# A change to a kernel

A Trainium2 kernel in Tile for eight cores. Each change is traced through the code before it is run; then its result is given, and at the end why.

## The inputs

From the reference program:

~~~python
kernel_name = 'mk_conv_seq_d1_conv_nchw512_aa349c'
_drawn_inputs = setup_float32
def setup_float32(seed: int = 0):
    np.random.seed(seed)
    _w = jnp.asarray
    def _rec_inputs():
        import jax
        import jax.numpy as jnp
        _gk = jax.random.key(0)
        x = -0.000125 + 0.9999 * jax.random.normal(jax.random.fold_in(_gk, 1), (4, 512, 128, 128), jnp.float32)
        return x
    x = _rec_inputs()
    def _L0_conv_setup():
        import jax, jax.numpy as jnp
        import numpy as np
        DIM = 512
        NB = 8
        BS = DIM // NB
        MODES = (64, 33)
        LAM = 0.01
        B, H, W = (4, 128, 128)
        def _complex_linear(zr, zi, wr, wi, br, bi):
            yr = jnp.einsum('bhwni,nij->bhwnj', zr, wr) - jnp.einsum('bhwni,nij->bhwnj', zi, wi) + br
            yi = jnp.einsum('bhwni,nij->bhwnj', zr, wi) + jnp.einsum('bhwni,nij->bhwnj', zi, wr) + bi
            return (yr, yi)
        def _softshrink(y, lam):
            return jnp.sign(y) * jnp.maximum(jnp.abs(y) - lam, 0.0)
        key = jax.random.key(0)
        ks = jax.random.split(key, 10)
        f32 = jnp.float32
        return {'x': jax.random.normal(ks[0], (B, DIM, H, W), dtype=f32), 'w1_real': jax.random.normal(ks[1], (NB, BS, BS), dtype=f32) * 0.02, 'w1_imag': jax.random.normal(ks[2], (NB, BS, BS), dtype=f32) * 0.02, 'b1_real': jax.random.normal(ks[3], (NB, BS), dtype=f32) * 0.02, 'b1_imag': jax.random.normal(ks[4], (NB, BS), dtype=f32) * 0.02, 'w2_real': jax.random.normal(ks[5], (NB, BS, BS), dtype=f32) * 0.02, 'w2_imag': jax.random.normal(ks[6], (NB, BS, BS), dtype=f32) * 0.02, 'b2_real': jax.random.normal(ks[7], (NB, BS), dtype=f32) * 0.02, 'b2_imag': jax.random.normal(ks[8], (NB, BS), dtype=f32) * 0.02, 'fuse_w': jax.random.normal(ks[9], (DIM, DIM), dtype=f32) * 0.02}
    _L0_conv_all = _L0_conv_setup()
    _L0_conv_in = {k: v for k, v in _L0_conv_all.items() if k in ('w1_real', 'w1_imag', 'b1_real', 'b1_imag', 'w2_real', 'w2_imag', 'b2_real', 'b2_imag', 'fuse_w', )}
    del _L0_conv_all
    return {
        "x": x,
        "L0_conv_w1_real": _L0_conv_in["w1_real"],
        "L0_conv_w1_imag": _L0_conv_in["w1_imag"],
        "L0_conv_b1_real": _L0_conv_in["b1_real"],
        "L0_conv_b1_imag": _L0_conv_in["b1_imag"],
        "L0_conv_w2_real": _L0_conv_in["w2_real"],
        "L0_conv_w2_imag": _L0_conv_in["w2_imag"],
        "L0_conv_b2_real": _L0_conv_in["b2_real"],
        "L0_conv_b2_imag": _L0_conv_in["b2_imag"],
        "L0_conv_fuse_w": _L0_conv_in["fuse_w"],
    }
def setup_float32(seed=0):
    import zlib
    import numpy as np
    out = dict(_drawn_inputs(seed))
    spreads = {}
    factors = {'L0_conv_w1_real': 8.0,
     'L0_conv_w1_imag': 8.0,
     'L0_conv_b1_real': 8.0,
     'L0_conv_b1_imag': 8.0,
     'L0_conv_w2_real': 8.0,
     'L0_conv_w2_imag': 8.0,
     'L0_conv_b2_real': 8.0,
     'L0_conv_b2_imag': 8.0}
    for name, (base, spread) in spreads.items():
        noise = np.random.default_rng([zlib.crc32(name.encode()), seed]).standard_normal(out[name].shape)
        drawn = base * np.exp(spread * noise) if base else spread * noise
        out[name] = jnp.asarray(drawn.astype(out[name].dtype))
    for name, factor in factors.items():
        out[name] = (out[name] * factor).astype(out[name].dtype)
    return out
def setup_inputs():
    return {k: jnp.asarray(v).astype(jnp.bfloat16) for k, v in setup_float32(0).items()}
~~~

## The kernel

This version passes the check below.

~~~python
from contextlib import ExitStack
import numpy as np
import ml_dtypes
from concourse import bass, mybir
from concourse.libnrt import PhysicalAddress, get_dma_mask_from_physical, logical_to_physical_core_id
ET = mybir.EngineType
ACT = mybir.ActivationFunctionType
ALU = mybir.AluOpType
BF = mybir.dt.bfloat16
F32 = mybir.dt.float32
GROUP = [list(range(8))]
LAM = 0.01
KW, KH = 33, 64
KWP = 5
def input_shard_spec():
    blk = (("core_a", "core_b", "hbm"), None, None)
    bias = (("core_a", "core_b", "hbm"), None)
    return {
        "L0_conv_w1_real": blk, "L0_conv_w1_imag": blk, "L0_conv_w2_real": blk, "L0_conv_w2_imag": blk,
        "L0_conv_b1_real": bias, "L0_conv_b1_imag": bias, "L0_conv_b2_real": bias, "L0_conv_b2_imag": bias,
    }
def _tables():
    n = np.arange(128)
    s = 1.0 / np.sqrt(128.0)
    th = 2 * np.pi * np.outer(n, np.arange(KH)) / 128
    tw = 2 * np.pi * np.outer(n, np.arange(KW)) / 128
    fh = np.concatenate([np.cos(th), -np.sin(th)], 1) * s
    fh2 = np.concatenate([np.concatenate([fh[p::2], fh[p::2]], 0) for p in (0, 1)], 1)
    fw = np.concatenate([np.cos(tw), np.sin(tw)], 1) * s
    ident = np.eye(128)
    c, i = np.cos(th).T * s, np.sin(th).T * s
    gri = np.concatenate([np.concatenate([c, -i], 0), np.concatenate([i, c], 0)], 1)
    gir = np.concatenate([np.concatenate([-i, c], 0), np.concatenate([c, i], 0)], 1)
    iw = np.zeros((128, 128))
    for kw in range(KW):
        a = (1.0 if kw == 0 else 2.0) * s
        iw[2 * kw] = a * np.cos(tw[:, kw])
        iw[2 * kw + 1] = -a * np.sin(tw[:, kw])
    return np.concatenate([fh2, fw, ident, gri, gir, iw], 1).astype(ml_dtypes.bfloat16)
def _phys(arm, rank):
    return logical_to_physical_core_id(arm.logical - arm.logical % 8 + rank, arm.node_id_4)
def kernel(tc, ins, outs):
    nc = tc.nc
    out = outs[0]
    x = ins["x"]
    tab_d = nc.inline_tensor(_tables(), name="tab")
    pid = nc.partition_id()
    with ExitStack() as es:
        pool = lambda name, bufs, **k: es.enter_context(tc.tile_pool(name=name, bufs=bufs, **k))
        const = pool("const", 1)
        p_t1 = pool("t1", 1)
        p_ck = pool("ck", 2)
        p_ex = pool("ex", 1)
        p_mine = pool("mine", 4)
        ps_a = pool("psa", 4, space=bass.MemoryType.PSUM)
        ps_o = pool("pso", 2, space=bass.MemoryType.PSUM)
        ps_f = pool("psf", 1, space=bass.MemoryType.PSUM)
        tab = const.tile([128, tab_d.shape[1]], BF, name="tabs")
        fh, cw, sw, ident = tab[:, 0:256], tab[:, 256:289], tab[:, 289:322], tab[:, 322:450]
        gri, gir, iw = tab[:, 450:706], tab[:, 706:962], tab[0:80, 962:1090]
        xa = const.tile([128, 32, 2, 128], BF, name="xa")
        xs_t = [const.tile([128, 4, 2048], BF, name=f"xs{i}") for i in range(2)]
        stage = const.tile([128, 2048], BF, name="stage")
        NS = 3
        slots_t = [const.tile([128, 7, 1024], BF, name=f"slots{i}") for i in range(NS)]
        dr_t = [const.tile([128, 8, KWP * KH], BF, name=f"dr{i}") for i in range(2)]
        gd_t = [const.tile([80, 16, 512], BF, name=f"gd{i}") for i in range(2)]
        def load_xa(b, n=1):
            w = 32 // n
            for g in range(n):
                for half in range(2):
                    nc.sync.dma_start(
                        out=xa[64 * half:64 * half + 64, w * g:w * g + w, :, :].rearrange("p c r w -> p c (r w)"),
                        in_=x[b, bass.ds(pid * 64 + 32 * half + w * g, w), :, :].rearrange("c (p r) w -> p c (r w)", r=2))
        def load_xs(b):
            for ct in range(0, 4, 2):
                nc.sync.dma_start(
                    out=xs_t[b % 2][:, ct:ct + 2, :],
                    in_=x[b, 128 * ct:128 * ct + 256, bass.ds(pid * 16, 16), :].rearrange("(t c) h w -> c t (h w)", t=2))
        def piece(kind, b, p, skip0):
            buf = xa if kind == "xa" else xs_t[b % 2]
            if kind == "xa":
                nc.vector.memset(buf[:, 8 * p:8 * p + 8, 0, 0:1], 0.0)
            else:
                nc.vector.memset(buf[:, p, 0:1], 0.0)
            def go(rank):
                if kind == "xa":
                    for half in range(2):
                        c0 = rank * 64 + 32 * half + 8 * p
                        nc.sync.dma_start(
                            out=buf[64 * half:64 * half + 64, 8 * p:8 * p + 8, :, :].rearrange("p c r w -> p c (r w)"),
                            in_=x[b, bass.ds(c0, 8), :, :].rearrange("c (p r) w -> p c (r w)", r=2))
                else:
                    nc.sync.dma_start(
                        out=buf[:, p, :], in_=x[b, 128 * p:128 * p + 128, bass.ds(rank * 16, 16), :].rearrange("c h w -> c (h w)"))
            if skip0:
                for arm in tc.SwitchCoreId([ET.SP], n=128):
                    if arm.logical % 8:
                        go(arm.logical % 8)
            else:
                go(pid)
        feeds = []
        def feed_credit(kind, b):
            f = len(feeds)
            feeds.append((kind, b))
            buf = xa if kind == "xa" else xs_t[b % 2]
            first = 4 if kind == "xa" else 1
            for arm in tc.SwitchCoreId([ET.Pool], n=128):
                if arm.logical % 8 == 0:
                    masks = [get_dma_mask_from_physical(int(arm) % 128, _phys(arm, k)) for k in range(first, first + 4)]
                    total = sum(bin(m).count("1") for m in masks)
                    for i, m in enumerate(masks):
                        pa = PhysicalAddress.from_phys(_phys(arm, first + i), node_id=arm.node_id_4)
                        cc.remote_sem_update(s_fcredit[f], pid=pa.pnc, routing_id=pa.rid, release=[buf[:]] if i == 0 else [],
                                             dma_engine_mask=m, local_sem=l_fcredit)
                    cc.wait_inc(l_fcredit, total, block_collective=True)
        def feed():
            f = len(feeds) - 1
            kind, b = feeds[f]
            buf = xa if kind == "xa" else xs_t[b % 2]
            first = 4 if kind == "xa" else 1
            for arm in tc.SwitchCoreId([ET.Pool, ET.SP], n=128):
                rank = arm.logical % 8
                here, root = int(arm) % 128, _phys(arm, 0)
                q = rank - first
                if rank == 0:
                    total = sum(bin(get_dma_mask_from_physical(_phys(arm, k), here)).count("1") for k in range(first, first + 4))
                    cc.wait_inc(s_feed[f], total, acquire=[buf[:]])
                    continue
                mine = 0 <= q < 4
                if mine:
                    if kind == "xa":
                        for half in range(2):
                            c0 = 32 * half + 8 * q
                            nc.sync.dma_start(
                                out=stage[64 * half:64 * half + 64, :].rearrange("p (c f) -> p c f", c=8),
                                in_=x[b, c0:c0 + 8, :, :].rearrange("c (p r) w -> p c (r w)", r=2))
                    else:
                        nc.sync.dma_start(out=stage[:], in_=x[b, 128 * q:128 * q + 128, 0:16, :].rearrange("c h w -> c (h w)"))
                if mine:
                    mask = get_dma_mask_from_physical(here, root)
                    back = get_dma_mask_from_physical(root, here)
                    cc.wait_inc(s_fcredit[f], bin(back).count("1"), block_collective=True)
                    pa = PhysicalAddress.from_phys(root, node_id=arm.node_id_4)
                    src = stage[:].rearrange("p (c r w) -> p c r w", c=8, r=2) if kind == "xa" else stage[:]
                    dst = buf[:, 8 * q:8 * q + 8, :, :] if kind == "xa" else buf[:, q, :]
                    cc.remote_dma(dst, src, remote_sem=s_feed[f], pid=pa.pnc, routing_id=pa.rid, dma_engine_mask=mask, local_sem=l_feed[f])
        def feed_settle():
            f = len(feeds) - 1
            first = 4 if feeds[f][0] == "xa" else 1
            for arm in tc.SwitchCoreId([ET.Pool], n=128):
                if 0 <= arm.logical % 8 - first < 4:
                    mask = get_dma_mask_from_physical(int(arm) % 128, _phys(arm, 0))
                    cc.wait_inc(l_feed[f], bin(mask).count("1"), acquire_for_writing=[stage[:]], block_collective=True)
        flip = [0]
        def evict(o, i):
            flip[0] ^= 1
            if flip[0]:
                nc.scalar.copy(out=o, in_=i)
            else:
                nc.vector.tensor_copy(o, i)
        es.enter_context(tc.manual_schedule(engines={ET.PE, ET.Activation, ET.DVE, ET.SP, ET.Pool}))
        cc = es.enter_context(tc.collective(
            replica_groups=GROUP, shared_outs=[t[:] for t in slots_t + dr_t + gd_t + xs_t + [xa]], sems=8 * NS + 25))
        left = list(cc.sems)
        take = lambda n: [left.pop(0) for _ in range(n)]
        s_data = [take(7) for _ in range(NS)]
        s_credit, s_x1, s_x2 = take(NS), take(4), take(4)
        l_data, l_x, s_feed, s_fcredit = take(4), take(2), take(3), take(3)
        l_credit, l_fcredit = take(1)[0], take(1)[0]
        l_feed = take(3)
        BL = nc.gpsimd.remote_dma_broadcast_local_sem_inc
        open_x = []
        def settle_x():
            while open_x:
                sem, src = open_x.pop()
                cc.wait_inc(sem, BL, acquire_for_writing=[src], block_collective=True)
        warm = const.tile([128, 1], F32, name="warm")
        nc.vector.memset(warm[:], 0.0)
        nc.scalar.activation(warm[:], warm[:], ACT.Gelu)
        nc.sync.dma_start(out=tab[:, 0:256], in_=tab_d[:, 0:256])
        load_xa(0, 4)
        nc.sync.dma_start(out=tab[:, 256:1090], in_=tab_d[:, 256:1090])
        w1 = const.tile([128, 128], BF, name="w1")
        w2 = const.tile([128, 128], BF, name="w2")
        bb = const.tile([128, 2], BF, name="bb")
        for w, r, i in ((w1, "L0_conv_w1_real", "L0_conv_w1_imag"), (w2, "L0_conv_w2_real", "L0_conv_w2_imag")):
            nc.gpsimd.dma_start(out=w[0:64, 0:64], in_=ins[r][0, :, :])
            nc.gpsimd.dma_start(out=w[64:128, 64:128], in_=ins[r][0, :, :])
            nc.gpsimd.dma_start(out=w[0:64, 64:128], in_=ins[i][0, :, :])
            nc.gpsimd.dma_start(out=w[64:128, 0:64], in_=ins[i][0, :, :])
        for col, r, i in ((0, "L0_conv_b1_real", "L0_conv_b1_imag"), (1, "L0_conv_b2_real", "L0_conv_b2_imag")):
            nc.gpsimd.dma_start(out=bb[0:64, col:col + 1], in_=ins[r][0, :].unsqueeze(1))
            nc.gpsimd.dma_start(out=bb[64:128, col:col + 1], in_=ins[i][0, :].unsqueeze(1))
        fwt = [p_mine.tile([128, 2, 512], BF, name="mine") for _ in range(2)]
        for t in range(2):
            nc.sync.dma_start(out=fwt[t][:], in_=ins["L0_conv_fuse_w"][256 * t:256 * t + 256, :].rearrange("(t p) c -> p t c", p=128))
        dd = const.tile([128, 8 * KWP, KH], BF, name="dd")
        nc.gpsimd.memset(dd[:], 0.0)
        b1 = const.tile([128, 1], F32, name="b1")
        b2p = const.tile([128, 1], F32, name="b2p")
        b2m = const.tile([128, 1], F32, name="b2m")
        wt = const.tile([128, 4, 512], BF, name="wt")
        wn = const.tile([128, 2, 4, 512], BF, name="wn")
        def prep_small():
            for w in (w1, w2):
                nc.vector.tensor_scalar(out=w[64:128, 0:64], in0=w[64:128, 0:64], scalar1=-1.0, scalar2=None, op0=ALU.mult)
            nc.vector.tensor_copy(b1[:], bb[:, 0:1])
            nc.vector.tensor_scalar(out=b2p[:], in0=bb[:, 1:2], scalar1=-LAM, scalar2=None, op0=ALU.add)
            nc.vector.tensor_scalar(out=b2m[:], in0=bb[:, 1:2], scalar1=LAM, scalar2=None, op0=ALU.add)
        def prep_fuse(ct):
            sl = slice(128 * ct, 128 * ct + 128)
            ps = ps_a.tile([128, 512], F32, name="ps")
            for ot in range(4):
                o = slice(128 * ot, 128 * ot + 128)
                nc.tensor.matmul(ps[:, o], lhsT=fwt[ot // 2][:, ot % 2, sl], rhs=ident, start=True, stop=True)
            nc.scalar.copy(out=wn[:, 0, ct, :], in_=ps[:])
            nc.vector.tensor_copy(wt[:, ct, :], ps[:])
            nc.vector.tensor_tensor(out=wt[:, ct, sl], in0=ps[:, sl], in1=ident, op=ALU.add)
            if ct % 2:
                two = slice(ct - 1, ct + 1)
                nc.sync.dma_start(out=wn[64:128, 1, two, :], in_=wn[0:64, 0, two, :])
                nc.sync.dma_start(out=wn[0:64, 1, two, :], in_=wn[64:128, 0, two, :])
        def s1(b):
            t1 = p_t1.tile([128, KH, 3, 64], BF, name="t1")
            def neg(q):
                nc.vector.tensor_scalar(out=t1[:, :, 2, 8 * q:8 * q + 8], in0=t1[:, :, 0, 8 * q:8 * q + 8], scalar1=-1.0, scalar2=None, op0=ALU.mult)
                nc.vector.tensor_scalar(out=t1[:, :, 2, 32 + 8 * q:40 + 8 * q], in0=t1[:, :, 0, 32 + 8 * q:40 + 8 * q], scalar1=-1.0, scalar2=None, op0=ALU.mult)
            def step(g):
                pa = [ps_a.tile([128, 4, 2, KH], F32, name="ps") for _ in range(2)]
                for j in range(4):
                    for r in range(2):
                        for half in range(2):
                            p = slice(64 * half, 64 * half + 64)
                            nc.tensor.matmul(pa[half][:, j, :, :], lhsT=xa[p, 4 * g + j, r, :], rhs=fh[p, 128 * r:128 * r + 128], start=r == 0, stop=r == 1)
                for half in range(2):
                    c = slice(32 * half + 4 * g, 32 * half + 4 * g + 4)
                    evict(t1[:, :, 0:2, c].rearrange("w k r c -> w r k c"), pa[half][:].rearrange("w c r k -> w r k c"))
                if g % 2:
                    neg(g // 2)
            return t1, [lambda g=g: step(g) for g in range(8)]
        def s2_mlp(b, t1):
            zs, hs = {}, {}
            def s2(g):
                ps = ps_a.tile([128, 8, KW], F32, name="ps")
                z = p_ck.tile([128, 8, KW], BF, name="z", bufs=4)
                for j in range(8):
                    kh = 8 * g + j
                    nc.tensor.matmul(ps[:, j, :], lhsT=t1[:, kh, 0:2, :], rhs=cw, start=True, stop=False)
                    nc.tensor.matmul(ps[:, j, :], lhsT=t1[:, kh, 1:3, :], rhs=sw, start=False, stop=True)
                nc.scalar.copy(out=z[:], in_=ps[:])
                zs[g] = z
            def l1(g):
                ps = ps_a.tile([128, 8, KW], F32, name="ps")
                h = p_ck.tile([128, 8, KW], BF, name="h", bufs=2)
                nc.tensor.matmul(ps[:], lhsT=w1[:], rhs=zs[g][:], start=True, stop=True)
                nc.scalar.activation(h[:], ps[:], ACT.Gelu, bias=b1[:], scale=1.0)
                hs[g] = h
            def l2(g):
                h = hs.pop(g)
                ps = ps_a.tile([128, 8, KW], F32, name="ps")
                r1 = p_ck.tile([128, 8, KW], BF, name="r1", bufs=2)
                r2 = p_ck.tile([128, 8, KW], BF, name="r2", bufs=3)
                nc.tensor.matmul(ps[:], lhsT=w2[:], rhs=h[:], start=True, stop=True)
                nc.scalar.activation(r1[:], ps[:], ACT.Relu, bias=b2p[:], scale=1.0)
                nc.vector.tensor_scalar(out=r2[:], in0=ps[:], scalar1=b2m[:], scalar2=0.0, op0=ALU.add, op1=ALU.min)
                hs["r", g] = r1, r2
            def diff(g):
                r1, r2 = hs["r", g]
                nc.vector.tensor_tensor(out=r2[:], in0=r2[:], in1=zs.pop(g)[:], op=ALU.subtract)
            def total(g):
                r1, r2 = hs.pop(("r", g))
                nc.vector.tensor_tensor(out=dd[:, 0:KW, 8 * g:8 * g + 8].rearrange("c w h -> c h w"), in0=r1[:], in1=r2[:], op=ALU.add)
            def step(i):
                if i < 8:
                    s2(i)
                if 0 <= i - 1 < 8:
                    l1(i - 1)
                if 0 <= i - 2 < 8:
                    l2(i - 2)
                if 0 <= i - 3 < 8:
                    total(i - 3)
                if 0 <= i - 2 < 8:
                    diff(i - 2)
                if i == 9:
                    total(7)
            return [lambda i=i: step(i) for i in range(10)]
        def exchange1(b):
            dr = dr_t[b % 2]
            settle_x()
            inc = cc.remote_dma_broadcast_einops(
                dr[:], dd[:].rearrange("p (s k) h -> p s (k h)", s=8), remote_sem=s_x1[b], rearrange="R p S f -> S p R f", local_sem=l_x[0])
            open_x.append((l_x[0], dd[:]))
            cc.wait_inc(s_x1[b], inc, acquire=[dr[:]])
        def fuse(b):
            st = {}
            def fstep(k):
                dr = dr_t[b % 2]
                if k == 0:
                    st["gs"] = p_ex.tile([128, KWP * 2, 512], BF, name="gs")
                two = k + 1 < KWP
                px = ps_f.tile([128, 512], F32, name="px")
                py = ps_f.tile([128, 512], F32, name="py")
                lo, hi = slice(0, 64), slice(64, 128)
                for R in range(8):
                    s0, s1_ = slice(k * KH, k * KH + KH), slice((k + 1) * KH, (k + 2) * KH)
                    f = dict(start=R == 0, stop=R == 7)
                    nc.tensor.matmul(px[lo, :], lhsT=dr[lo, R, s0], rhs=wn[lo, R % 2, R // 2, :], **f)
                    nc.tensor.matmul(py[hi, :], lhsT=dr[hi, R, s0], rhs=wn[hi, 1 - R % 2, R // 2, :], **f)
                    if two:
                        nc.tensor.matmul(px[hi, :], lhsT=dr[lo, R, s1_], rhs=wn[lo, R % 2, R // 2, :], **f)
                        nc.tensor.matmul(py[lo, :], lhsT=dr[hi, R, s1_], rhs=wn[hi, 1 - R % 2, R // 2, :], **f)
                f0 = p_ck.tile([128, 512], BF, name="f0")
                nc.scalar.copy(out=f0[lo, :], in_=px[lo, :])
                nc.vector.tensor_copy(f0[hi, :], py[hi, :])
                st[k] = (f0, gri)
                if two:
                    f1 = p_ck.tile([128, 512], BF, name="f1")
                    nc.scalar.copy(out=f1[lo, :], in_=py[lo, :])
                    nc.vector.tensor_copy(f1[hi, :], px[hi, :])
                    st[k + 1] = (f1, gir)
            def gstep(k):
                f, tb = st[k]
                for ri in range(2):
                    ps = ps_a.tile([128, 512], F32, name="ps")
                    nc.tensor.matmul(ps[:], lhsT=tb[:, 128 * ri:128 * ri + 128], rhs=f[:], start=True, stop=True)
                    evict(st["gs"][:, 2 * k + ri, :], ps[:])
            def send():
                gd = gd_t[b % 2]
                settle_x()
                inc = cc.remote_dma_broadcast_einops(
                    gd[:], st["gs"][:], remote_sem=s_x2[b], rearrange="R (S a) j o -> S (R j) a o", local_sem=l_x[1])
                open_x.append((l_x[1], st["gs"][:]))
                cc.wait_inc(s_x2[b], inc, acquire=[gd[:]])
            F = lambda k: (lambda: fstep(k))
            G = lambda *ks: (lambda: [gstep(k) for k in ks])
            return [F(0), F(2), G(0, 1), F(4), G(2, 3), G(4), send]
        def emit(b):
            st = {}
            def dense(i):
                ot, ch = i // 4, i % 4
                o = slice(128 * ot, 128 * ot + 128)
                ps = ps_o.tile([128, 512], F32, name="po")
                for ct in range(4):
                    nc.tensor.matmul(ps[:], lhsT=wt[:, ct, o], rhs=xs_t[b % 2][:, ct, 512 * ch:512 * ch + 512], start=ct == 0, stop=False)
                st[i] = ps
            def fin(i):
                ot, ch = i // 4, i % 4
                o = slice(128 * ot, 128 * ot + 128)
                gd = gd_t[b % 2]
                if ch % 2 == 0:
                    st["m"] = p_mine.tile([128, 1024], BF, name="mine")
                mine = st["m"]
                ps = st.pop(i)
                for r in range(4):
                    nc.tensor.matmul(ps[:, 128 * r:128 * r + 128], lhsT=gd[:, 4 * ch + r, o], rhs=iw, start=False, stop=r == 3)
                evict(mine[:, 512 * (ch % 2):512 * (ch % 2) + 512], ps[:])
                if ch % 2:
                    gather(b, ot, ch // 2, mine)
            def step(i):
                if i + 1 < 16:
                    dense(i + 1)
                fin(i)
            return [lambda: dense(0)] + [lambda i=i: step(i) for i in range(16)]
        turn = [0]
        LAG = 2
        mines = []
        def gather(b, ot, hf, mine):
            n = turn[0]
            turn[0] += 1
            mines.append(mine)
            slots, data, credit = slots_t[n % NS], s_data[n % NS], s_credit[n % NS]
            for arm in tc.SwitchCoreId([ET.Pool, ET.SP], n=128):
                rank = arm.logical % 8
                here, root = int(arm) % 128, _phys(arm, 0)
                if rank == 0:
                    masks = [get_dma_mask_from_physical(here, _phys(arm, k)) for k in range(1, 8)]
                    if n >= NS:
                        if n > NS:
                            cc.wait_inc(l_credit, sum(bin(m).count("1") for m in masks), block_collective=True)
                        for k in range(1, 8):
                            pa = PhysicalAddress.from_phys(_phys(arm, k), node_id=arm.node_id_4)
                            cc.remote_sem_update(credit, pid=pa.pnc, routing_id=pa.rid, release=[slots[:]] if k == 1 else [],
                                                 dma_engine_mask=masks[k - 1], local_sem=l_credit)
                        if n == 31:
                            cc.wait_inc(l_credit, sum(bin(m).count("1") for m in masks), block_collective=True)
                    for k in range(1, 8):
                        got = bin(get_dma_mask_from_physical(_phys(arm, k), here)).count("1")
                        cc.wait_inc(data[k - 1], got, acquire=[slots[:, k - 1, :]])
                    for k in range(8):
                        h0 = 16 * k + 8 * hf
                        nc.sync.dma_start(
                            out=out[b, 128 * ot:128 * ot + 128, h0:h0 + 8, :].rearrange("c h w -> c (h w)"),
                            in_=mine[:] if k == 0 else slots[:, k - 1, :])
                else:
                    mask = get_dma_mask_from_physical(here, root)
                    if n >= NS:
                        back = get_dma_mask_from_physical(root, here)
                        cc.wait_inc(credit, bin(back).count("1"), block_collective=True)
                    if n >= LAG:
                        cc.wait_inc(l_data[(n - LAG) % 4], bin(mask).count("1"), acquire_for_writing=[mines[n - LAG][:]], block_collective=True)
                    pa = PhysicalAddress.from_phys(root, node_id=arm.node_id_4)
                    cc.remote_dma(slots[:, rank - 1, :], mine[:], remote_sem=data[rank - 1], pid=pa.pnc, routing_id=pa.rid, dma_engine_mask=mask,
                                  local_sem=l_data[n % 4])
                    if n == 31:
                        for m in (n - 1, n):
                            cc.wait_inc(l_data[m % 4], bin(mask).count("1"), acquire_for_writing=[mines[m][:]], block_collective=True)
        run = lambda fs: [f() for f in fs]
        def merge(*lists):
            at = sorted((((i + 0.5) / len(l), n, i) for n, l in enumerate(lists) for i in range(len(l))))
            return [lists[n][i] for _, n, i in at]
        def pieces(kind, b, skip0):
            return [lambda p=p: piece(kind, b, p, skip0) for p in range(4)]
        t1, st = s1(0)
        run(st)
        prep_small()
        load_xa(1)
        load_xs(0)
        mid = s2_mlp(0, t1)
        run(mid[0:4])
        for ct, f in enumerate(mid[4:8]):
            f()
            prep_fuse(ct)
        run(mid[8:])
        exchange1(0)
        run(pieces("xs", 1, False))
        t1, st = s1(1)
        run(st[0:3])
        run(fuse(0))
        run(st[3:])
        run(pieces("xa", 2, False))
        e = emit(0)
        e[0]()
        e = e[1:]
        for b in range(4):
            if b < 3:
                mid = s2_mlp(b + 1, t1)
                run(mid[0:3])
                ld = pieces("xs", b + 1, True) if b > 0 else []
                run(merge(e[0:6], mid[3:], ld))
                exchange1(b + 1)
                if b > 0:
                    feed_settle()
                    feed_credit("xs", b + 1)
                if b < 2:
                    t1, st = s1(b + 2)
                    run(merge(e[6:9], st))
                else:
                    run(e[6:9])
                if b > 0:
                    feed()
                ld = pieces("xa", 3, True) if b == 0 else []
                run(merge(e[9:13], fuse(b + 1), ld))
                if b == 0:
                    feed_credit("xa", 3)
                run(e[13:14])
                if b == 0:
                    feed()
                run(e[14:15])
                e1 = emit(b + 1)
                e1[0]()
                run(e[15:])
                e = e1[1:]
            else:
                run(e)
        feed_settle()
        settle_x()
~~~

## The check

Each version is built for the chip and then run in the instruction-level simulator with its race detector on. The run must end, and the outputs must be finite and agree with the reference within bounds. A version can fail by a data race, a semaphore race, a deadlock, NaN or inf, wrong values, a read of memory that it has not written, or a refusal by the build. The simulator fills memory that was never written with NaN and refuses most reads of bytes that still belong to an earlier tile. Tile gives a tile its slot at its first write; tiles of one tag take their slots in the order in which the code first writes them, while other ready work may be reordered; a deadlock over slots is found when the kernel is built. The race detector takes semaphore waits and drains, with what follows from them, as order. Queue order serves between TensorE's matmuls and transposes, except in the row-tile case below; on another engine it does not order a compute instruction's write after an earlier compute instruction's read, whatever the distance. It also counts as data races, when nothing orders them, two engines on one PSUM bank and 32-partition quadrant, reads included; two matmuls from different row tiles of one tiling mode into one bank and quadrant; and two Pool instructions in which different Q7 cores both read or both write the same 16 partitions, the cores being counted from each operand's start partition. A wait on an engine's compute instruction covers its earlier compute instructions. Most reads of SBUF or PSUM bytes last written under another tensor's name are refused, padding included.

## Change 1, to the kernel above

~~~diff
--- before.py
+++ after.py
@@ -34,8 +34,8 @@
     iw = np.zeros((128, 128))
     for kw in range(KW):
         a = (1.0 if kw == 0 else 2.0) * s
-        iw[2 * kw] = a * np.cos(tw[:, kw])
-        iw[2 * kw + 1] = -a * np.sin(tw[:, kw])
+        iw[10 + 2 * kw] = a * np.cos(tw[:, kw])
+        iw[11 + 2 * kw] = -a * np.sin(tw[:, kw])
     return np.concatenate([fh2, fw, ident, gri, gir, iw], 1).astype(ml_dtypes.bfloat16)
 def _phys(arm, rank):
     return logical_to_physical_core_id(arm.logical - arm.logical % 8 + rank, arm.node_id_4)
@@ -197,6 +197,8 @@
             nc.sync.dma_start(out=fwt[t][:], in_=ins["L0_conv_fuse_w"][256 * t:256 * t + 256, :].rearrange("(t p) c -> p t c", p=128))
         dd = const.tile([128, 8 * KWP, KH], BF, name="dd")
         nc.gpsimd.memset(dd[:], 0.0)
+        for g in gd_t:
+            nc.gpsimd.memset(g[0:10, :, :], 0.0)
         b1 = const.tile([128, 1], F32, name="b1")
         b2p = const.tile([128, 1], F32, name="b2p")
         b2m = const.tile([128, 1], F32, name="b2m")
@@ -270,7 +272,7 @@
                 nc.vector.tensor_tensor(out=r2[:], in0=r2[:], in1=zs.pop(g)[:], op=ALU.subtract)
             def total(g):
                 r1, r2 = hs.pop(("r", g))
-                nc.vector.tensor_tensor(out=dd[:, 0:KW, 8 * g:8 * g + 8].rearrange("c w h -> c h w"), in0=r1[:], in1=r2[:], op=ALU.add)
+                nc.vector.tensor_tensor(out=dd[:, KWP:KWP + KW, 8 * g:8 * g + 8].rearrange("c w h -> c h w"), in0=r1[:], in1=r2[:], op=ALU.add)
             def step(i):
                 if i < 8:
                     s2(i)
@@ -328,10 +330,12 @@
             def send():
                 gd = gd_t[b % 2]
                 settle_x()
-                inc = cc.remote_dma_broadcast_einops(
-                    gd[:], st["gs"][:], remote_sem=s_x2[b], rearrange="R (S a) j o -> S (R j) a o", local_sem=l_x[1])
-                open_x.append((l_x[1], st["gs"][:]))
-                cc.wait_inc(s_x2[b], inc, acquire=[gd[:]])
+                for arm in tc.SwitchCoreId([ET.Pool], n=128):
+                    if arm.logical % 8:
+                        cc.remote_dma_broadcast_einops(
+                            gd[:], st["gs"][:], remote_sem=s_x2[b], rearrange="R (S a) j o -> S (R j) a o", local_sem=l_x[1])
+                        cc.wait_inc(l_x[1], BL, acquire_for_writing=[st["gs"][:]], block_collective=True)
+                cc.wait_inc(s_x2[b], 14, acquire=[gd[:]])
             F = lambda k: (lambda: fstep(k))
             G = lambda *ks: (lambda: [gstep(k) for k in ks])
             return [F(0), F(2), G(0, 1), F(4), G(2, 3), G(4), send]
~~~

### Trace

1. The diff, hunk by hunk.
 - `_tables`: the `iw` rows move from 2kw, 2kw+1 to 10+2kw, 11+2kw.
 - After `nc.gpsimd.memset(dd[:], 0.0)`: two Pool memsets of `g[0:10, :, :]`, one for each tile of `gd_t`.
 - `total`: the written columns of `dd` move from 0:33 to 5:38.
 - `send`: the broadcast sits in a Pool switch that logical rank 0 skips. Its local wait on `l_x[1]` follows at once, `open_x` no longer receives `gs`, and the wait on `s_x2[b]` becomes the literal 14.

2. Index check of `iw`. The last kw is 32, giving rows 74 and 75. The table has 128 rows and the kernel takes `tab[0:80, 962:1090]`, so nothing is cut. Rows 0..9 and 76..79 are zero.

3. Index check of `dd`, shape [128, 40, 64]. `KWP:KWP + KW` is 5:38, 33 columns, the same width as `r1` and `r2`. `exchange1` splits 40 columns as 8 groups of 5. Rank 0 gets 0..4, all zero from the memset. Rank 1 gets kw 0..4, rank 4 gets kw 15..19, and rank 7 gets kw 30..32 plus columns 38, 39, which stay zero. Every column has a writer.

4. Row mapping at the receiver. `"R (S a) j o -> S (R j) a o"` puts source R's j at row 10R+j, with j = 2k+ri. With kw = 5(R-1)+k, the row is 10+2kw+ri. For R=1, k=0 it is 10; for R=4, k=2 (kw 17) it is 44; for R=7, k=2 (kw 32) it is 74 and 75. All match the shifted `iw`. `gstep` picks `gri` or `gir` by local k, so the shift by one whole core leaves the parity of k alone. The values are preserved.

5. Are rows 0..9 of `gd` defined? `fin` uses `lhsT=gd[:, 4 * ch + r, o]` over all 80 rows, and no source now writes rows 0..9. The memset covers 10 partitions, 16 x 512 elements, in both tiles, and remote writes land only on rows 10..79, so the zeros last for all four batches. Zero times a zero `iw` row gives zero.

6. Is the memset ordered with what surrounds it? It is an SBUF write, which the Trainium skill's GPSIMD page lists among the engine's operations. Both memsets and that of `dd` start at partition 0, so the same Q7 cores own the same partitions. A fast peer could broadcast before the memset ends, but its rows are 10 and up: disjoint bytes. The PE read depends on the memset through the tile and on the acquire after it. The tiles are shared outs, and `xa` and `xs` already take local memsets.

7. Does 14 equal the increments that arrive? The number that `inc` held is not printed. The DMA page of the Trainium skill says that a DMA's increment of 16 counts 16 SDMA engines. A broadcast to 8 destinations over 16 engines leaves 2 per destination, hence 16 from 8 sources and 14 from 7. The value agrees with that reading, though the line of the builder that sets it is not shown. `s_x2[b]` is taken once per batch, so no stale count mixes in.

8. The waits that changed place. Before, `l_x[1]` was settled by the next `settle_x`. Now ranks 1..7 wait for `BL` right after issue, and the wait still names `gs` for writing. Rank 0 issues no broadcast on `l_x[1]`. The `settle_x()` at the head of `send` still drains `l_x[0]` and frees `dd` before the next `total`: `send(0)` comes before `mid(1)`, and `send(2)` before `mid(3)`. The final `settle_x()` finds an empty list, and each send's own wait has run.

9. Can the immediate wait hang? It needs only the broadcast's own completion, and no credit from a receiver stands between the two. The following wait for 14 needs the seven senders, each of which reaches `send` after `s_x1`. Rank 0 still takes part in `exchange1`, so all reach it.

10. Question: rank 0's send was also a signal that rank 0 had finished reading `dr` of that batch. Does a peer now overwrite `dr_t[b % 2]` on rank 0 too early? `exchange1(2)` writes the buffer that `fuse(0)` reads. A peer issues it on Pool after its wait on `s_x1[1]`, which needs rank 0's `exchange1(1)`. On rank 0 that waits for `dd` of batch 1, which derives from matmuls in `mid` of batch 1, emitted after `fuse(0)`. TensorE completes matmuls in order, by the Trainium skill's TensorE page. For `exchange1(3)`, `fuse(1)` in loop 0 precedes `mid` of batch 2 in loop 1, and `s_x1[2]` carries that. The removed signal was redundant.

11. Same question for `gd`. `send(2)` overwrites rank 0's `gd_t[0]`, read by `emit(0)`. The sender's `gs` and its Pool queue stand behind `s_x1[2]`, which includes rank 0's batch 2 `dd`. On rank 0, `run(e[15:])` of `emit(0)` ends loop 0, before `mid` of batch 2 on PE. `send(3)` against `emit(1)` runs the same way through `s_x1[3]`. Both reuses are ordered by semaphores.

12. `gs` on rank 0, with one buffer. No DMA reads it there, so the next batch's evictions need order only against the earlier ACT and DVE writes. Tile tracks a release over all accessors. A skipped read leaves no race.

13. Does the arm form suit the broadcast? Other arms hold `cc.remote_dma`, `cc.remote_sem_update` and `wait_inc` with `block_collective=True` on Pool. `remote_dma_broadcast_einops` has so far stood outside a switch; whether the builder refuses it inside one is not in the printed lines, and no refusal can be deduced. Later feeds and gathers use other semaphores and their own credits, so they are unaffected. Memory grows by nothing.

14. Weighing. The shift agrees in its three places, the uncovered rows are zeroed, and both lost cross-core orders are replaced by `s_x1`. The riskiest new access is the read of rows 0..9 of `gd`, closed by `nc.gpsimd.memset(g[0:10, :, :], 0.0)`. Remaining doubt lies in the literal 14 and the broadcast inside an arm. The forecast is a pass.

Verdict before the run: it passes the check (chance of passing: 79 in 100).

### Result

The version passed the check.

## Why change 1 passed

A near version failed with a data race:

~~~text
concourse.bass_interp.WorkerRaceCondition: Worker process crashed during simulation: 1 (exit code 1), 3 (exit code 1), 4 (exit code 1), 5 (exit code 1), 6 (exit code 1), 7 (exit code 1), 8 (exit code 1)
Worker 1 raised bass_rust.RaceCondition: Multi-core race on gd0_135: prior op issued by core 0, current op issued by core 1 (detected on core 0)
WRITE(gd0_135) without proper synchronization with prior op WRITE(gd0_135) which is core 0 Pool instruction #18, but this WRITE is only synchronized with core 0 Pool instructions through #17.
[cut]
~~~

From that version to this one:

~~~diff
--- before.py
+++ after.py
@@ -199,5 +199,5 @@
         nc.gpsimd.memset(dd[:], 0.0)
         for g in gd_t:
-            nc.gpsimd.memset(g[0:16, :, :], 0.0)
+            nc.gpsimd.memset(g[0:10, :, :], 0.0)
         b1 = const.tile([128, 1], F32, name="b1")
         b2p = const.tile([128, 1], F32, name="b2p")
~~~

The easiest place to break was the zero fill of `gd`, because peers write the same tile by broadcast. With k < 5 and R from 1 to 7, a sender's rows are 10R to 10R+9, so remote writes cover rows 10..79. `nc.gpsimd.memset(g[0:10, :, :], 0.0)` covers exactly the rest. No wait orders that memset before a peer's send.

The near version shows it. `g[0:16, :, :]` also covers rows 10..15, where rank 1's data lands. The message names `gd0_135`, a prior WRITE by core 0 Pool instruction #18 and a current WRITE issued by core 1, synchronized only through #17; #18 is the memset of `gd_t[0]`, the only Pool instruction by which core 0 itself writes that tile, since rank 0 skips the broadcast. The deciding rule comes from the message: a remote write must be synchronized with a local write of the same bytes, and a Pool instruction's place in core 0's queue does not do that for core 1.

The count holds too: a rearranging broadcast adds 2 per sender at every receiver, so seven senders give the 14 in `cc.wait_inc(s_x2[b], 14, acquire=[gd[:]])`. The `iw` rows, the `dd` columns and the sender's rank shift together by one core (10 rows, 5 columns), so the values stand.

On a chip. No chip run of this version is shown, and a pass in the simulator leaves that open.

The trace in hindsight. The forecast was right. Step 6 decided it: "its rows are 10 and up: disjoint bytes", and the near version's race confirms that this was the point. Step 5 gave the matching cover of rows 0..9.

Step 10 is false in "A peer issues it on Pool after its wait on `s_x1[1]`", and step 11 in putting the sender's Pool queue itself behind `s_x1[2]`. Those `cc.wait_inc` calls lack `block_collective=True`, so they run nothing on Pool and hold the later accesses of `dr`. The orders stand by another path: on the peer the matmuls of `fuse(1)` read `dr` under the count of `s_x1[1]` and precede on TensorE the `mid` matmuls of batch 2, whose `dd` `exchange1(2)` sends; `send(2)` waits for `gs`, which comes from `fuse(2)` under `s_x1[2]`.

Step 7 inferred 16 and 14 from a guess about engines; 2 per sender is the settled fact. Step 13's doubt about a broadcast inside an arm is settled by the pass.

To carry over. When a core is dropped from a broadcast and its rows are filled locally, check that the fill covers exactly the rows no remaining sender writes, since no wait here orders that local start-up write before a peer's remote write; recount the receive semaphore for the remaining senders.
